# A change to a kernel

A Trainium2 kernel in raw Bass. Each change is traced through the code before it is run; then its result is given, and at the end why.

## The inputs

From the reference program:

~~~python
kernel_name = 'mk_conv_seq_d2_conv_nchw96_r2_7472c2'
~~~

The reference program's inputs, by name, type and shape:

~~~text
x: float32 [8, 48, 96, 96]
L0_conv_w_f: float32 [192, 96, 3, 3]
L0_conv_b_f: float32 [192]
L0_conv_w_b: float32 [192, 96, 3, 3]
L0_conv_b_b: float32 [192]
L0_conv_w_proj: float32 [48, 96]
L0_conv_gamma: float32 [48]
L0_conv_beta: float32 [48]
L1_conv_w_pw1: float32 [288, 48]
L1_conv_bn1_g: float32 [288]
L1_conv_bn1_b: float32 [288]
L1_conv_bn1_m: float32 [288]
L1_conv_bn1_v: float32 [288]
L1_conv_w_dw: float32 [288, 1, 3, 3]
L1_conv_bnd_g: float32 [288]
L1_conv_bnd_b: float32 [288]
L1_conv_bnd_m: float32 [288]
L1_conv_bnd_v: float32 [288]
L1_conv_w_pw2: float32 [48, 288]
L1_conv_bn2_g: float32 [48]
L1_conv_bn2_b: float32 [48]
L1_conv_bn2_m: float32 [48]
L1_conv_bn2_v: float32 [48]
L1_conv_w_mask: float32 [1, 48]
L1_conv_b_mask: float32 [1]
L1_conv_w_sal: float32 [288, 48]
L1_conv_b_sal: float32 [288]
~~~

## The kernel

This version passes the check below. Parts that the changes do not touch are left out, as marked.

~~~python
from contextlib import ExitStack
import numpy as np
import concourse.bass as bass
from concourse import mybir
F32 = mybir.dt.float32
F32R = mybir.dt.float32r
I32 = mybir.dt.int32
ACT = mybir.ActivationFunctionType
ALU = mybir.AluOpType
AX = mybir.AxisListType
B, C, H, W = 8, 48, 96, 96
HB = B // 2
HC = 48
HID = 288
P = 128
LO, HI = 0, 64
PX = H * W
NH = HB * W
WP = W + 2
HG = 96
NG = HID // HG
TOPK = 144
EPS = 1e-5
S1, T1, TAP, SD, TD, W2, NPAR = 0, 1, 2, 11, 12, 13, 64
UNITS = 3
UC = 64
PE_TAPS = [0, 1]
ACT_TAPS = [2, 3]
DVE_TAPS = [4, 5, 6, 7, 8]
CH = 8
CPX = CH * W
NCH = H // CH
AGAIN = 6
X1_PART = 16 * W
CONSTS = 3 * P + HG + 2 * UNITS * UC
PKR = 2 * UNITS * P
PKF = UNITS * P + UNITS * len(PE_TAPS) * P + UNITS * 13 + 2
PK_DIAG = UNITS * P
PK_PAR = PK_DIAG + UNITS * len(PE_TAPS) * P
PK_S2 = PK_PAR + UNITS * 13
KINDS = ((0, 1), (1, 4), (4, 7))
def at_least(eng, sem, value):
    if not isinstance(value, int) or value > 0:
# ... lines 44 to 287 stand in the diff
    with ExitStack() as ctx:
        def sem(name):
            return ctx.enter_context(nc.semaphore(name))
        wp = ctx.enter_context(nc.sbuf_tensor("wp", [P, 64], F32))
        h_in = [ctx.enter_context(nc.sbuf_tensor(f"h_in{n}", [P, ROWS, B, W], F32)) for n in range(BUFS)]
        ps = ctx.enter_context(nc.psum_tensor("proj", [P, TURN, 512], F32))
        wp_loaded, gaps_zero = sem("wp_loaded"), sem("gaps_zero")
        h_loaded = [sem(f"h_loaded{n}") for n in range(BUFS)]
        row_summed, row_kept, row_measured = sem("row_summed"), sem("row_kept"), sem("row_measured")
        block = ctx.enter_context(nc.Block())
        @block.sync
        def _(sp):
            sp.dma_start(wp[:], w_proj).then_inc(wp_loaded, 16)
            def body(i, first):
                for n in range(BUFS):
                    if first:
                        sp.wait_ge(gaps_zero, n + 1)
                    r = TURN * i + ROWS * n
                    at_least(sp, row_summed, r - TURN + ROWS)
                    for d in range(2):
                        sp.dma_start(h_in[n][64 * d:64 * d + HC], h_rows[BUFS * i + n, d]).then_inc(h_loaded[n], 16)
            body(0, True)
            with sp.Fori(1, H // TURN) as i:
                body(i, False)
        @block.tensor
        def _(pe):
            pe.wait_ge(wp_loaded, 16)
            def body(i, first):
                for k in range(TURN):
                    if k % ROWS == 0:
                        pe.wait_ge(h_loaded[k // ROWS], 32 * i + 32)
                    at_least(pe, row_kept, TURN * (i - 1) + k + 1)
                    for half in range(2):
                        mm = nc.tensor.matmul(ps[64 * half:64 * half + 64, k, 0:NH], wp[:],
                                              h_in[k // ROWS][:, k % ROWS, HB * half:HB * half + HB, :],
                                              start=True, stop=True)
                    mm.then_inc(row_summed, 1)
            body(0, True)
            with pe.Fori(1, H // TURN) as i:
                body(i, False)
        @block.scalar
        def _(act):
            with act.Fori(0, H // TURN) as i:
                for k in range(TURN):
                    act.wait_ge(row_summed, TURN * i + k + 1)
                    nc.scalar.activation(y[:, :, bass.ds(TURN * i + k, 1), :],
                                         ps[:, k, 0:NH].rearrange("p (b r w) -> p b r w", b=HB, r=1),
                                         ACT.Identity).then_inc(row_kept, 1)
        @block.vector
        def _(dve):
            for n in range(BUFS):
                nc.vector.memset(h_in[n][:], 0.0).then_inc(gaps_zero, 1)
            with dve.Fori(0, H // TURN) as i:
                for k in range(TURN):
                    dve.wait_ge(row_kept, TURN * i + k + 1)
                    nc.vector.bn_stats(stats[:, bass.ds((TURN * i + k) * 6, 6)],
                                       y[:, :, bass.ds(TURN * i + k, 1), :]).then_inc(row_measured, 1)
            dve.wait_ge(row_measured, H)
PACKS_STORED = (32 * (HB // 2), 32 * (HB // 2 + 1))
STORES = (8, 12, 7)
assert sum(STORES) * X1_PART == HB * PX + AGAIN * CPX
def store_x1(sp, y, x1_lanes, x1_stored, i):
    part = i % (HB * PX // X1_PART)
    sp.dma_start(x1_lanes[:, i * X1_PART:(i + 1) * X1_PART],
                 y[0:HI + C].rearrange("p b r w -> p (b r w)")[:, part * X1_PART:(part + 1) * X1_PART]
                 ).then_inc(x1_stored, 16)
def residual(nc, y, stats, consts, norms, x_lanes, x1_lanes, sums, folded, x1_stored, prefetch):
    PART = X1_PART
    PARTS = HB * PX // PART
    BUFS = 3
    with ExitStack() as ctx:
        def sb(name, shape, dt=F32):
            return ctx.enter_context(nc.sbuf_tensor(name, shape, dt))
        def sem(name):
            return ctx.enter_context(nc.semaphore(name))
        pairing = sb("pairing", [P, P])
        nv = sb("nv", [P, 4, 8])
        half_stat = sb("half_stat", [P, 2])
        moments = sb("moments", [P, 2])
        root = sb("root", [P, 8])
        ratio = sb("ratio", [P, 8])
        tmp = sb("tmp", [P, 8])
        x_in = [sb(f"x_in{n}", [P, PART]) for n in range(BUFS)]
        part_sums = sb("part_sums", [P, PARTS])
        ps = ctx.enter_context(nc.psum_tensor("moment_ps", [P, 2], F32))
        pairing_loaded, nv_loaded, x_gaps = sem("pairing_loaded"), sem("nv_loaded"), sem("x_gaps")
        x_loaded = [sem(f"x2_loaded{n}") for n in range(BUFS)]
        step, averaged, rooted, relued, added = (sem(n) for n in ("step", "averaged", "rooted", "relued", "added"))
        block = ctx.enter_context(nc.Block())
        @block.sync
        def _(sp):
            sp.dma_start(pairing[:], consts[:, 0:P]).then_inc(pairing_loaded, 16)
            sp.dma_start(nv[:], norms).then_inc(nv_loaded, 16)
            def load(i, n):
                for half in range(2):
                    sp.dma_start(x_in[n][64 * half:64 * half + C],
                                 x_lanes[half, :, bass.ds((BUFS * i + n) * PART, PART)]).then_inc(x_loaded[n], 16)
# ... lines 385 to 401 left out
        def _(act):
# ... lines 403 to 405 left out
            with act.Fori(0, PARTS // BUFS) as i:
                for n in range(BUFS):
                    at = y[:].rearrange("p b r w -> p (b r w)")[:, bass.ds((BUFS * i + n) * PART, PART)]
                    nc.scalar.activation(at, at, ACT.Relu, bias=folded[:, 1, 7:8],
                                         scale=folded[:, 0, 7:8]).then_inc(relued, 1)
        @block.vector
        def _(dve):
            for n in range(BUFS):
                nc.vector.memset(x_in[n][:], 0.0).then_inc(x_gaps, 1)
            count = [0]
            def then(ins):
                count[0] += 1
                ins.then_inc(step, 1)
                dve.wait_ge(step, count[0])
            then(nc.vector.bn_aggr(half_stat[:], stats[:]))
            then(nc.vector.tensor_copy(moments[:, 0:1], half_stat[:, 0:1]))
            then(nc.vector.scalar_tensor_tensor(moments[:, 1:2], half_stat[:, 0:1], half_stat[:, 0:1],
                                                half_stat[:, 1:2], ALU.mult, ALU.add))
# ... lines 424 to 428 left out
            nc.vector.tensor_scalar(ratio[:, 0:1], half_stat[:, 0:1], half_stat[:, 0:1], -1.0, ALU.mult,
                                    ALU.mult).then_inc(x_gaps, 1)
            dve.wait_ge(x_gaps, BUFS + 2)
            then(nc.vector.tensor_tensor(nv[:, 0, 7:8], ratio[:, 0:1], half_stat[:, 1:2], ALU.add))
            then(nc.vector.tensor_scalar(tmp[:], nv[:, 0, :], EPS, None, ALU.add))
            dve.wait_ge(rooted, 1)
            then(nc.vector.reciprocal(ratio[:], root[:]))
            then(nc.vector.tensor_tensor(ratio[:], ratio[:], tmp[:], ALU.mult))
            then(nc.vector.tensor_tensor(ratio[:], ratio[:], root[:], ALU.add))
            then(nc.vector.tensor_scalar(root[:], ratio[:], 0.5, None, ALU.mult))
            then(nc.vector.reciprocal(ratio[:], root[:]))
            then(nc.vector.tensor_tensor(folded[:, 0, :], ratio[:], nv[:, 1, :], ALU.mult))
            nc.vector.tensor_tensor(tmp[:], folded[:, 0, :], nv[:, 3, :], ALU.mult).then_inc(x_gaps, 1)
            dve.wait_ge(x_gaps, BUFS + 3)
            then(nc.vector.tensor_tensor(folded[:, 1, :], nv[:, 2, :], tmp[:], ALU.subtract))
            with dve.Fori(0, PARTS // BUFS) as i:
                for n in range(BUFS):
                    dve.wait_ge(relued, BUFS * i + n + 1)
                    dve.wait_ge(x_loaded[n], 32 * i + 32)
                    at = y[:].rearrange("p b r w -> p (b r w)")[:, bass.ds((BUFS * i + n) * PART, PART)]
                    nc.vector.scalar_tensor_tensor(at, at, 1.0, x_in[n][:], ALU.mult, ALU.add,
                                                   accum_out=part_sums[:, bass.ds(BUFS * i + n, 1)]).then_inc(added, 1)
            dve.wait_ge(added, PARTS)
            then(nc.vector.tensor_reduce(sums[:], part_sums[:].rearrange("p (b n) -> p b n", b=HB), AX.X, ALU.add))
def selection(nc, sums, folded, cst, ws, bs, par, loaded, place, passes, y, x1_lanes, x1_stored):
    with ExitStack() as ctx:
        def sb(name, shape, dt=F32):
            return ctx.enter_context(nc.sbuf_tensor(name, shape, dt))
        def sem(name):
            return ctx.enter_context(nc.semaphore(name))
        ident, ones = cst[:, P:2 * P], cst[:, 2 * P:3 * P]
        before = cst[:, 3 * P:3 * P + HG]
        sal = sb("sal", [HG, NG, B])
        spread = [sb(f"spread{n}", [HG, NG, HG]) for n in range(2)]
        above = sb("above", [HG, NG, B])
        chosen = sb("chosen", [HG, NG, B])
        scratch = sb("scratch", [HG, NG, HID])
        most = sb("most", [HG, 1])
        ps_s = ctx.enter_context(nc.psum_tensor("ps_s", [P, NG, B], F32))
        ps_b = [ctx.enter_context(nc.psum_tensor(f"ps_b{n}", [P, 512], F32)) for n in range(2)]
        ps_p = ctx.enter_context(nc.psum_tensor("ps_p", [P, NG, B], F32))
        ps_t = ctx.enter_context(nc.psum_tensor("ps_t", [P, B], F32))
        dve_did, pe_did, act_did = (sem(n) for n in ("dve_did", "pe_did", "act_did"))
# ... lines 472 to 479 left out
        def _(dve):
# ... lines 481 to 485 left out
            dve.wait_ge(loaded, 80)
# ... lines 487 to 490 left out
            def spread_out(b):
                for g in range(NG):
                    do(nc.vector.tensor_scalar(spread[b % 2][:, g, :], ident[0:HG, 0:HG], sal[:, g, b:b + 1], None,
# ... lines 494 to 496 left out
            for b in range(B):
                if b + 1 < B:
                    spread_out(b + 1)
                dve.wait_ge(pe_did, marks_pe("spread", b))
# ... lines 501 to 521 left out
        def _(pe):
            def did(mm, name):
                mm.then_inc(pe_did, 1)
                t[0] += 1
                assert t[0] == marks_pe(*name), name
            pe.wait_ge(loaded, 80)
            for g in range(NG):
                for half in range(2):
                    mm = nc.tensor.matmul(ps_s[0:HG, g, HB * half:HB * half + HB], ws[:, half, g, :], sums[:],
# ... lines 531 to 533 left out
            for b in range(B):
                pe.wait_ge(dve_did, marks["spread", b])
# ... lines 536 to 540 left out
            first = True
            for g in range(NG):
                for k in range(g + 1):
                    nc.tensor.matmul(ps_p[0:HG, g, :], (before if k == g else ones)[0:HG, 0:HG], chosen[:, k, :],
                                     start=first, stop=(g == NG - 1 and k == g), skip_group_check=True)
                    first = False
            for g in range(NG):
                mm = nc.tensor.matmul(ps_t[0:HG, :], ones[0:HG, 0:HG], chosen[:, g, :], start=(g == 0), stop=(g == NG - 1))
# ... lines 549 to 556 left out
def gather(nc, q, cst, par, w1, place, folded, pack_r, pack_f, packs_r, packs_f, stored, passes, y, x1_lanes,
           x1_stored):
    with ExitStack() as ctx:
        def sem(name):
            return ctx.enter_context(nc.semaphore(f"{name}_{q}"))
# ... lines 562 to 565 left out
        ps_w = [ctx.enter_context(nc.psum_tensor(f"ps_w{q}{n}", [P, 512], F32)) for n in range(2)]
        ps_q = [ctx.enter_context(nc.psum_tensor(f"ps_q{q}{n}", [P, 512], F32)) for n in range(2)]
        cleared, onehot_ready, gathered, copied, low_ready, packed = (
            sem(n) for n in ("cleared", "onehot_ready", "gathered", "copied", "low_ready", "packed"))
        before = [q * PACKS_STORED[n] for n in range(2)]
# ... lines 571 to 579 left out
        def _(sp):
            def program():
                def store(at, n):
                    sp.dma_start(packs_r[at], pack_r[n][:].bitcast(F32)).then_inc(stored[n], 16)
                    sp.dma_start(packs_f[at], pack_f[n][:]).then_inc(stored[n], 16)
# ... lines 585 to 599 left out
        def _(pe):
            def program():
                for pair in range(HB):
# ... lines 603 to 605 left out
                    for half in range(2):
                        lanes = slice(64 * half, 64 * half + 64)
# ... lines 608 to 610 left out
                        for u in range(UNITS):
                            for g in range(NG):
                                mm = nc.tensor.matmul(ps_q[n][lanes, u * NPAR:(u + 1) * NPAR],
                                                      onehot[n][half][:, g, u * UC:(u + 1) * UC], par[:, g, :],
                                                      start=(g == 0), stop=(g == NG - 1), skip_group_check=True)
                    mm.then_inc(gathered, 1)
            guarded(pe, program)
        @block.scalar
        def _(act):
            def program():
                for pair in range(HB):
                    n = pair % 2
                    act.wait_ge(copied, pair + 1)
                    for u in range(UNITS):
                        for k, tap in enumerate(PE_TAPS):
                            at = PK_DIAG + (u * len(PE_TAPS) + k) * P
                            col = PK_PAR + u * 13 + TAP + tap
# ... lines 628 to 632 left out
        def _(dve):
            def program():
                for n in range(2):
                    if q == 0:
                        nc.vector.memset(pack_r[n][:].bitcast(F32), 0.0)
                        clear = nc.vector.memset(pack_f[n][:], 0.0)
                    else:
                        dve.wait_ge(stored[n], before[n])
                        clear = nc.vector.memset(pack_f[n][:, PK_S2 + 1:PK_S2 + 2], 0.0)
                clear.then_inc(cleared, 1)
# ... lines 643 to 655 left out
                for pair in range(HB):
# ... lines 657 to 663 left out
                    src = ps_w[n][:, 0:UNITS * UC].rearrange("p (u r) -> p u r", u=UNITS)
                    got = ps_q[n][:, 0:UNITS * NPAR].rearrange("p (u m) -> p u m", u=UNITS)
                    for half in range(2):
                        lanes = slice(64 * half, 64 * half + 64)
# ... lines 668 to 672 left out
                    for half in range(2):
                        lanes = slice(64 * half, 64 * half + 64)
# ... lines 675 to 678 left out
def bottleneck(nc, w_mask, b_mask, x1_lanes, out_lanes, packs_r, packs_f, passes, packs_stored):
    AHEAD = 3
    NT = len(DVE_TAPS)
    with ExitStack() as ctx:
        def sb(name, shape, dt=F32):
            return ctx.enter_context(nc.sbuf_tensor(name, shape, dt))
        def sem(name):
            return ctx.enter_context(nc.semaphore(name))
# ... lines 687 to 693 left out
        base = [sb(f"base{n}", [P, CPX]) for n in range(3)]
# ... lines 695 to 704 left out
        ps1 = [ctx.enter_context(nc.psum_tensor(f"ps1_{n}", [P, 2, 512], F32)) for n in range(2)]
        psd = ctx.enter_context(nc.psum_tensor("psd", [P, 2, 512], F32))
        ps2 = ctx.enter_context(nc.psum_tensor("ps2", [P, 2, 512], F32))
        gaps_clear = sem("gaps_clear")
        mask_loaded, wm_split, borders = sem("mask_loaded"), sem("wm_split"), sem("borders")
        pack_in = [sem(f"pack_in{n}") for n in range(2)]
        x1_in = [sem(f"x1_in{n}") for n in range(3)]
        base_in = [sem(f"base_in{n}") for n in range(3)]
        out_stored = [sem(f"out_stored{n}") for n in range(3)]
        xh_done, xl_done, logits_done, z_done, zm_done, out_done = (
            sem(n) for n in ("xh_done", "xl_done", "logits_done", "z_done", "zm_done", "out_done"))
        pw1_done = sem("pw1_done")
        relu1_done, taps_done, psd_read, chain, acc_done, prod_done, pair_sum, full_done, relu2_done, pw2_done = (
            sem(n) for n in ("relu1_done", "taps_done", "psd_read", "chain", "acc_done", "prod_done", "pair_sum",
                             "full_done", "relu2_done", "pw2_done"))
        above_done, below_done = sem("above_done"), sem("below_done")
# ... lines 721 to 751 left out
        def _(sp):
            for n in range(3):
                sp.sem_inc(out_stored[n], 16)
            for k in range(5):
# ... lines 756 to 767 left out
                sp.dma_start(x1[k % 3][0:HI + C], x1_lanes[:, k * CPX:(k + 1) * CPX]).then_inc(x1_in[k % 3], 16)
            sp.wait_ge(gaps_clear, 6)
            npass = sp.value_load(passes[0:1, 0:1], min_val=1, max_val=2)
            def one_pass(q):
# ... lines 772 to 774 left out
                def load_x1(pair, Ci, k, n):
                    sp.wait_ge(xl_done, Ci - 2)
                    sp.dma_start(x1[n][0:HI + C], x1_lanes[:, cols(pair, k)]).then_inc(x1_in[n], 16)
                def load_base(pair, Ci, k, n):
                    sp.wait_ge(out_done, Ci - 2)
                    sp.dma_start(base[n][0:HI + C], before[:, cols(pair, k)]).then_inc(base_in[n], 16)
# ... lines 781 to 811 left out
        def _(pe):
# ... lines 813 to 817 left out
            def pw1(Ci, n, pp, u):
# ... lines 819 to 829 left out
                for m in range(2):
                    for i, (w, v) in enumerate(((hi, xh[n]), (hi, xl[n]), (lo, xh[n]))):
                        mm = nc.tensor.matmul(ps1[u % 2][:, m, 0:NH], w, v[:, m * NH:(m + 1) * NH],
                                              start=(i == 0), stop=(i == 2))
                mm.then_inc(pw1_done, 1)
            def taps(Ci, slot, pp, j):
# ... lines 836 to 838 left out
                for m in range(2):
                    for i, tap in enumerate(PE_TAPS):
                        at = PK_DIAG + (j * len(PE_TAPS) + i) * P
                        mm = nc.tensor.matmul(psd[:, m, 0:NH], pk_f[pp][:, at:at + P], window(j, slot, tap)[:, m],
                                              start=(i == 0), stop=(i == len(PE_TAPS) - 1))
                mm.then_inc(taps_done, 1)
            def pw2(Ci, pp, j):
# ... lines 846 to 848 left out
                for m in range(2):
                    mm = nc.tensor.matmul(ps2[:, m, 0:NH], pk_f[pp][:, j * P:(j + 1) * P], h2[j][:, m * NH:(m + 1) * NH],
# ... lines 851 to 878 left out
        def _(act):
# ... lines 880 to 888 left out
            def high(Ci, n, loads):
# ... lines 890 to 904 left out
            def halo(Ci, n, edge=False):
                prev = (n + 2) % 3
                act.wait_ge(relu1_done, 3 * Ci + 3)
                last, first = h1[:, :, prev, CH, 1:1 + W], h1[:, :, n, 1, 1:1 + W]
                if edge:
                    last = first = zeros[:, :, 0:W]
# ... lines 911 to 1053 left out
def build(nc, x_steps, x_lanes, w_gates, w_kinds, w_proj, norms, consts, w_sal, b_sal, hid, w_pw1, w_mask, b_mask, out):
# ... lines 1055 to 1059 left out
    with ExitStack() as ctx:
        def sb(name, shape, dt=F32):
            return ctx.enter_context(nc.sbuf_tensor(name, shape, dt))
# ... lines 1063 to 1069 left out
        with ExitStack() as own:
# ... lines 1071 to 1073 left out
            cst = own.enter_context(nc.sbuf_tensor("cst", [P, CONSTS], F32))
# ... lines 1075 to 1077 left out
            ws = own.enter_context(nc.sbuf_tensor("ws", [P, 2, NG, HG], F32))
            bs = own.enter_context(nc.sbuf_tensor("bs", [HG, NG], F32))
            loaded = own.enter_context(nc.semaphore("selection_loaded"))
# ... lines 1081 to 1089 left out
def kernel(x, L0_conv_w_f, L0_conv_b_f, L0_conv_w_b, L0_conv_b_b, L0_conv_w_proj, L0_conv_gamma, L0_conv_beta,
# ... lines 1091 to 1098 left out
    def halves(a):
        out = np.zeros((P,) + a.shape[1:], np.float32)
        out[LO:LO + C] = a
        out[HI:HI + C] = a
        return out
    w_gates = np.zeros((P, 7, 2, 2, P), np.float32)
# ... lines 1105 to 1121 left out
    w_gates = w_gates.reshape(P, 7, 4, P)
    w_kinds = np.zeros((P, 2, 2), np.float32)
    w_kinds[0:96, 0, 0] = 1.0
    w_kinds[97, 0, 0] = 1.0
# ... lines 1126 to 1132 left out
    for kind, (one, mid, two) in enumerate(((L1_conv_bn1_v, L1_conv_bnd_v, L1_conv_bn2_v),
                                            (L1_conv_bn1_g, L1_conv_bnd_g, L1_conv_bn2_g),
                                            (L1_conv_bn1_b, L1_conv_bnd_b, L1_conv_bn2_b),
                                            (L1_conv_bn1_m, L1_conv_bnd_m, L1_conv_bn2_m))):
# ... lines 1137 to 1144 left out
        for other in range(2):
# ... lines 1146 to 1168 left out
    x_steps = np.zeros((H, HI + C, B, W), np.float32)
# ... lines 1170 to 1184 left out
~~~

## The check

Each version is built for the chip and then run in the instruction-level simulator with its race detector on. The run must end, and the outputs must be finite and agree with the reference within bounds. A version can fail by a data race, a semaphore race, a deadlock, NaN or inf, wrong values, a read of memory that it has not written, or a refusal by the build. The simulator fills memory that was never written with NaN and refuses most reads of bytes that still belong to an earlier tile.

## Change 1, to the kernel above

~~~diff
--- before.py
+++ after.py
@@ -44,244 +44,288 @@
         eng.wait_ge(sem, value)
 def recurrence(nc, x_steps, w_gates, w_kinds, h_rows):
     STEPS = H
-    PASSES = 7
+    SETS = 8
     FULL = B * WP
-    AHEAD_X = 2
+    XC = 16
+    XR = C - XC
+    KEEP = 40.0
     with ExitStack() as ctx:
         def sb(name, shape, dt=F32):
             return ctx.enter_context(nc.sbuf_tensor(name, shape, dt))
         def sem(name):
             return ctx.enter_context(nc.semaphore(name))
-        kinds = sb("kinds", [P, 2, 2])
-        w_raw = sb("w_raw", [P, PASSES, 4, P])
-        w_high = sb("w_high", [P, PASSES, 4, P], F32R)
-        w_part = sb("w_part", [P, 4, 4, P])
-        w_low = sb("w_low", [P, 4, 4, P], F32R)
-        spread = [[sb(f"spread{d}{e}", [P, B, WP], F32R) for e in range(2)] for d in range(2)]
-        single = [[sb(f"single{d}{e}", [P, B, WP], F32R) for e in range(2)] for d in range(2)]
-        double = [[sb(f"double{d}{e}", [P, B, WP], F32R) for e in range(2)] for d in range(2)]
-        x_raw = sb("x_raw", [P, 2, B, W])
-        x_parts = [sb(f"x_parts{e}", [P, 2, B, WP], F32R) for e in range(2)]
-        sig_i, sig_f, tanh_g, sig_o, i_g, f_c, cell, tanh_c = (
+        minus = sb("minus", [P, 1])
+        bias = sb("bias", [P, 4, 2])
+        w_raw = sb("w_raw", [P, SETS, 2, P])
+        w_high = sb("w_high", [P, SETS, 2, P], F32R)
+        w_low = sb("w_low", [P, SETS, 2, P], F32R)
+        state = [sb(f"state{e}", [P, 2, B, WP], F32R) for e in range(2)]
+        x_high = [sb(f"x_high{e}", [P, B, WP], F32R) for e in range(2)]
+        x_both = [sb(f"x_both{e}", [P, B, WP], F32R) for e in range(2)]
+        x_taps = [sb(f"x_taps{e}", [P, B, WP], F32R) for e in range(2)]
+        x_raw = [sb(f"x_raw{e}", [P, B, W]) for e in range(2)]
+        sig_i, sig_f, tanh_g, i_g, f_c, cell, tanh_c = (
             [sb(f"{n}{p}", [P, HB, W]) for p in range(2)]
-            for n in ("sig_i", "sig_f", "tanh_g", "sig_o", "i_g", "f_c", "cell", "tanh_c"))
+            for n in ("sig_i", "sig_f", "tanh_g", "i_g", "f_c", "cell", "tanh_c"))
+        sig_o = [sb(f"sig_o{e}", [P, B, W]) for e in range(2)]
         h_new = [sb(f"h_new{e}", [P, B, W]) for e in range(2)]
-        gates = [ctx.enter_context(nc.psum_tensor(f"gates{k}", [P, 2, 512], F32)) for k in range(4)]
-        w_loaded = [sem(f"w_loaded{n}") for n in range(3)]
-        kinds_loaded, w_high_ready, w_part_ready, w_ready = (
-            sem(n) for n in ("kinds_loaded", "w_high_ready", "w_part_ready", "w_ready"))
+        gates = [[ctx.enter_context(nc.psum_tensor(f"gates{p}{d}", [P, 2, 512], F32)) for d in range(2)] for p in range(2)]
+        w_loaded = [sem(f"w_loaded{n}") for n in range(2)]
+        w_clear, w_high_ready, w_low_ready = sem("w_clear"), sem("w_high_ready"), sem("w_low_ready")
+        minus_loaded, bias_loaded = sem("minus_loaded"), sem("bias_loaded")
         raw_in = [sem(f"raw_in{e}") for e in range(2)]
-        x_in = [[sem(f"x_in{d}{e}") for e in range(2)] for d in range(2)]
+        taps_in = [sem(f"taps_in{e}") for e in range(2)]
+        first_in = sem("first_in")
+        next_in = [sem(f"next_in{e}") for e in range(2)]
         h_stored = [sem(f"h_stored{e}") for e in range(2)]
-        parts_clear, zeroed, odd_zeroed, gates_zero = (
-            sem(n) for n in ("parts_clear", "zeroed", "odd_zeroed", "gates_zero"))
-        x_high, x_low = sem("x_high"), sem("x_low")
-        if_summed, go_summed, if_ready, tg_ready, so_ready = (
-            sem(n) for n in ("if_summed", "go_summed", "if_ready", "tg_ready", "so_ready"))
-        single_ready, double_ready, lo_ready = (sem(n) for n in ("single_ready", "double_ready", "lo_ready"))
-        fc_ready, ig_ready, cell_ready, tc_ready, h_ready = (
-            sem(n) for n in ("fc_ready", "ig_ready", "cell_ready", "tc_ready", "h_ready"))
+        dve_clear, pool_clear, cell_clear = sem("dve_clear"), sem("pool_clear"), sem("cell_clear")
+        x_ready, x_used = sem("x_ready"), sem("x_used")
+        if_summed = [sem(f"if_summed{d}") for d in range(2)]
+        go_summed = [sem(f"go_summed{d}") for d in range(2)]
+        sf_ready, tg_ready, so_ready, tc_ready = (sem(n) for n in ("sf_ready", "tg_ready", "so_ready", "tc_ready"))
+        fc_ready, ig_ready, cell_ready, h_ready = (sem(n) for n in ("fc_ready", "ig_ready", "cell_ready", "h_ready"))
+        hi_ready, lo_ready = sem("hi_ready"), sem("lo_ready")
         def halves(p):
             return slice(HB * p, HB * p + HB)
         def lanes(d):
             return slice(HI * d, HI * d + HC)
-        BOTH = slice(0, HI + HC)
         block = ctx.enter_context(nc.Block())
         def turns(eng, body):
             body(0, True, False)
             with eng.Fori(1, STEPS // 2 - 1) as i:
                 body(i, False, False)
             body(STEPS // 2 - 1, False, True)
+        def load_weights(eng, d):
+            def src(row, lanes_by, count, tap, taps):
+                a = w_gates[row:row + 1, 1 + tap, 2 * d:2 * d + 2, :]
+                return bass.AP(tensor=a.tensor, offset=a.offset, ap=[[lanes_by * 28 * P, count]] + taps + [[1, 2 * P]])
+            each = [[4 * P, 3]]
+            base = HI * d
+            even, last = 48 + 2 * XC, 112
+            eng.dma_start(w_raw[base:base + HC, 0:3], src(0, 1, HC, 0, each)).then_inc(w_loaded[d], 16)
+            eng.dma_start(w_raw[base + HC:base + HI, 0:3], src(48, 2, XC, 0, each)).then_inc(w_loaded[d], 16)
+            for n in range(2):
+                lane = base + 32 * n
+                eng.dma_start(w_raw[lane:lane + 16, 3:6], src(even, 2, 16, 0, each)).then_inc(w_loaded[d], 16)
+                eng.dma_start(w_raw[lane + 16:lane + 32, 3:6], src(last, 1, 16, 0, each)).then_inc(w_loaded[d], 16)
+            both = [[4 * P, 2]]
+            eng.dma_start(w_raw[base:base + 32, 6], src(even, 2, 16, 0, both)).then_inc(w_loaded[d], 16)
+            eng.dma_start(w_raw[base + 32:base + 64, 6], src(last, 1, 16, 0, both)).then_inc(w_loaded[d], 16)
+            eng.dma_start(w_raw[base:base + 16, 7], src(even, 2, 16, 2, [])).then_inc(w_loaded[d], 16)
+            eng.dma_start(w_raw[base + 16:base + 32, 7], src(last, 1, 16, 2, [])).then_inc(w_loaded[d], 16)
+        def load_bias(eng):
+            a = w_gates[96:97, 0, :, 0:HC]
+            for n in range(2):
+                column = bass.AP(tensor=a.tensor, offset=a.offset, ap=[[1, HC], [P, 4], [HI, 2], [1, 1]])
+                eng.dma_start(bias[HI * n:HI * n + HC], column, allow_slow_non_contiguous=True).then_inc(bias_loaded, 16)
         @block.sync
         def _(sp):
             def load_raw(t, e):
-                sp.dma_start(x_raw[BOTH, e], x_steps[t]).then_inc(raw_in[e], 16)
-            def load_x(t, e):
-                sp.wait_ge(x_low, t + 1)
                 for d in range(2):
-                    at_least(sp, go_summed, 4 * t - 5 + d)
-                    def flat(a):
-                        return a.bitcast(F32).rearrange("p b w -> p (b w)")
-                    def parts(c0, c1):
-                        return x_parts[e][HI * d + c0:HI * d + c1].bitcast(F32).rearrange("p s b w -> p s (b w)")
-                    high = parts(0, 32)
-                    taps = bass.AP(tensor=high.tensor, offset=high.offset, ap=[[2 * FULL, 32], [1, 3], [1, FULL - 2]])
-                    for to, src in ((flat(spread[d][e][0:96])[:, 0:FULL - 2], taps),
-                                    (flat(single[d][e][48:112]), high),
-                                    (flat(single[d][e][112:128]), parts(32, 48)[:, 0]),
-                                    (flat(double[d][e][48:64]), parts(32, 40)),
-                                    (flat(double[d][e][112:128]), parts(40, 48))):
-                        sp.dma_start(to, src).then_inc(x_in[d][e], 16)
+                    a = x_steps[t, HI * d + XC:HI * d + C]
+                    twice = bass.AP(tensor=a.tensor, offset=a.offset, ap=[[0, 2], [B * W, XR], [1, B * W]])
+                    sp.dma_start(x_raw[e][HI * d:HI * d + HI].rearrange("p b w -> p (b w)"), twice).then_inc(raw_in[e], 16)
+            def load_next(t, e):
+                for d in range(2):
+                    sp.dma_start(sig_o[e][HI * d + HC:HI * d + HI], x_steps[t, HI * d:HI * d + XC]).then_inc(next_in[e], 16)
+            def shift(e):
+                for d in range(2):
+                    a = x_high[e][HI * d:HI * d + XR].bitcast(F32).rearrange("p b w -> p (b w)")
+                    two = bass.AP(tensor=a.tensor, offset=a.offset, ap=[[FULL, XR], [1, 2], [1, FULL - 2]])
+                    to = x_taps[e][HI * d:HI * d + HI].bitcast(F32).rearrange("p b w -> p (b w)")[:, 0:FULL - 2]
+                    sp.dma_start(to, two).then_inc(taps_in[e], 16)
             def store_h(i, e):
-                sp.wait_ge(h_ready, 4 * i + 2 * e + 2)
                 for d in range(2):
                     two = i if d == 0 else i * -1 + (H // 2 - 1)
                     sp.dma_start(h_rows[two, d, :, e if d == 0 else 1 - e], h_new[e][lanes(d)]).then_inc(h_stored[e], 16)
             load_raw(0, 0)
-            for n, (a, b) in enumerate(KINDS):
-                sp.dma_start(w_raw[:, a:b], w_gates[:, a:b]).then_inc(w_loaded[n], 16)
-                if n == 0:
-                    sp.dma_start(kinds[:], w_kinds).then_inc(kinds_loaded, 16)
+            sp.wait_ge(dve_clear, 1)
+            for d in range(2):
+                sp.dma_start(h_new[1][HI * d + HC:HI * d + HI], x_steps[0, HI * d:HI * d + XC]).then_inc(first_in, 16)
+                a = w_kinds[0:1, 1, 0:1]
+                ones = bass.AP(tensor=a.tensor, offset=a.offset, ap=[[4, 32], [1, 1]])
+                sp.dma_start(minus[HI * d + 32:HI * d + 64], ones, allow_slow_non_contiguous=True).then_inc(minus_loaded, 16)
+            sp.wait_ge(w_clear, 1)
+            load_weights(sp, 0)
             load_raw(1, 1)
-            sp.wait_ge(zeroed, 8)
-            load_x(0, 0)
-            sp.wait_ge(odd_zeroed, 4)
+            for e in range(2):
+                load_next(1 + e, e)
+            for e in range(2):
+                sp.wait_ge(x_ready, 2 * e + 1)
+                shift(e)
             def body(i, first, last):
                 for e in range(2):
                     t = 2 * i + e
                     if not last:
-                        load_raw(t + AHEAD_X, e)
-                    if not (last and e == 1):
-                        load_x(t + 1, 1 - e)
-                    if e == 1:
-                        store_h(i, 0)
-                    elif not first:
-                        store_h(i - 1, 1)
+                        sp.wait_ge(x_ready, 2 * t + 2)
+                        load_raw(t + 2, e)
+                    if not (first and e == 0):
+                        sp.wait_ge(h_ready, 2 * t)
+                        store_h(i - 1 + e, 1 - e)
+                        if not last:
+                            load_next(t + 2, 1 - e)
+                    if not last:
+                        sp.wait_ge(x_ready, 2 * t + 5)
+                        shift(e)
             turns(sp, body)
+            sp.wait_ge(h_ready, 2 * STEPS)
             store_h(STEPS // 2 - 1, 1)
             for e in range(2):
                 sp.wait_ge(h_stored[e], 32 * STEPS // 2)
         @block.tensor
         def _(pe):
-            pe.wait_ge(zeroed, 8)
+            pe.wait_ge(w_high_ready, 1)
+            pe.wait_ge(w_low_ready, 1)
+            def product(p, d, m, w, n, moving, start=False, stop=False):
+                own = slice(HI * d, HI * d + HI)
+                return nc.tensor.matmul(gates[p][d][:, m, 0:NH], w[own, n, m, :], moving[own], start=start, stop=stop)
             def body(i, first, last):
-                for k in range(8):
-                    e, p, d = k // 4, k % 4 // 2, k % 2
-                    t, s = 2 * i + e, 8 * i + k
-                    if p == 0:
-                        pe.wait_ge(x_in[d][e], 80 * (i + 1))
-                    at_least(pe, so_ready, s - 3)
-                    for m in range(2):
-                        for n in range(PASSES):
-                            if first and k == 0 and m == 0 and n in (0, 1):
-                                pe.wait_ge(w_ready, n + 1)
-                            if first and k == 0 and m == 0 and n == 4:
-                                pe.wait_ge(w_high_ready, 3)
-                            if m == 0 and n == 1:
-                                at_least(pe, single_ready, s - 3)
-                            if m == 0 and n == 4:
-                                at_least(pe, double_ready, s - 3)
-                                at_least(pe, lo_ready, s - 3)
-                            moving, tap = ((spread, 0) if n == 0 else (single, n - 1) if n < 4 else (double, n - 4))
-                            mm = nc.tensor.matmul(gates[k % 4][:, m, 0:NH], (w_high if n >= 4 else w_low)[:, n, 2 * d + m, :],
-                                                  moving[d][e][:, halves(p), tap:tap + W],
-                                                  start=(n == 0), stop=(n == PASSES - 1))
-                        mm.then_inc(go_summed if m else if_summed, 1)
+                for e in range(2):
+                    for p in range(2):
+                        t = 2 * i + e
+                        q = 2 * t + p
+                        if p == 0:
+                            pe.wait_ge(x_ready, 2 * t + 2)
+                            pe.wait_ge(taps_in[e], 32 * (i + 1))
+                        at_least(pe, so_ready, q - 1)
+                        b = halves(p)
+                        for n in (3, 4, 5, 6, 7):
+                            if n < 6:
+                                w, x = w_high, x_both[e][:, b, n - 3:n - 3 + W]
+                            elif n == 6:
+                                w, x = w_low, x_taps[e][:, b, 0:W]
+                            else:
+                                w, x = w_low, x_high[e][:, b, 2:2 + W]
+                            for m in range(2):
+                                for d in range(2):
+                                    mm = product(p, d, m, w, n, x, start=(n == 3))
+                        if p == 1:
+                            mm.then_inc(x_used, 1)
+                        pe.wait_ge(hi_ready, q + 1)
+                        for m in range(2):
+                            for w in (w_high, w_low):
+                                for tap in range(3):
+                                    for d in range(2):
+                                        product(p, d, m, w, tap, state[e][:, 0, b, tap:tap + W])
+                            if m == 0:
+                                pe.wait_ge(lo_ready, q + 1)
+                            for tap in range(3):
+                                for d in range(2):
+                                    mm = product(p, d, m, w_high, tap, state[e][:, 1, b, tap:tap + W], stop=(tap == 2))
+                                    if tap == 2:
+                                        mm.then_inc(go_summed[d] if m else if_summed[d], 1)
             turns(pe, body)
         @block.scalar
         def _(act):
-            for n, (a, b) in enumerate(KINDS):
-                act.wait_ge(w_loaded[n], 16)
-                nc.scalar.activation(w_high[:, a:b], w_raw[:, a:b], ACT.Copy).then_inc(w_high_ready, 1)
-            act.wait_ge(gates_zero, 10)
+            act.wait_ge(w_clear, 1)
+            load_weights(act, 1)
+            load_bias(act)
+            for d in range(2):
+                act.wait_ge(w_loaded[d], 160)
+            nc.scalar.activation(w_high[:], w_raw[:], ACT.Copy).then_inc(w_high_ready, 1)
+            act.wait_ge(bias_loaded, 32)
+            act.wait_ge(pool_clear, 4)
+            def gate(out, p, d, m, col, func):
+                at = slice(HI * d, HI * d + HC)
+                return nc.scalar.activation(out[at], gates[p][d][col:col + HC, m, 0:NH].rearrange("p (b w) -> p b w", b=HB), func,
+                                            bias=bias[at, 2 * d + m, col // HI:col // HI + 1])
             def body(i, first, last):
-                for k in range(8):
-                    p, d = k % 4 // 2, k % 2
-                    s = 8 * i + k
-                    g = gates[k % 4]
-                    act.wait_ge(if_summed, s + 1)
-                    nc.scalar.activation(sig_i[p][lanes(d)], g[0:HC, 0, 0:NH], ACT.Sigmoid)
-                    nc.scalar.activation(sig_f[p][lanes(d)], g[HI:HI + HC, 0, 0:NH], ACT.Sigmoid).then_inc(if_ready, 1)
-                    act.wait_ge(go_summed, s + 1)
-                    nc.scalar.activation(tanh_g[p][lanes(d)], g[0:HC, 1, 0:NH], ACT.Tanh).then_inc(tg_ready, 1)
-                    nc.scalar.activation(sig_o[p][lanes(d)], g[HI:HI + HC, 1, 0:NH], ACT.Sigmoid).then_inc(so_ready, 1)
-                    if d == 1:
-                        q = 4 * i + k // 2
+                for e in range(2):
+                    for p in range(2):
+                        q = 4 * i + 2 * e + p
+                        for d in range(2):
+                            act.wait_ge(if_summed[d], q + 1)
+                            gate(sig_f[p], p, d, 0, HI, ACT.Sigmoid).then_inc(sf_ready, 1)
+                        for d in range(2):
+                            gate(sig_i[p], p, d, 0, 0, ACT.Sigmoid)
+                        for d in range(2):
+                            act.wait_ge(go_summed[d], q + 1)
+                            gate(tanh_g[p], p, d, 1, 0, ACT.Tanh).then_inc(tg_ready, 1)
+                        for d in range(2):
+                            o = gate(sig_o[e][:, halves(p)], p, d, 1, HI, ACT.Sigmoid)
+                        o.then_inc(so_ready, 1)
                         act.wait_ge(cell_ready, q + 1)
-                        nc.scalar.activation(tanh_c[p][BOTH], cell[p][BOTH], ACT.Tanh).then_inc(tc_ready, 1)
+                        nc.scalar.activation(tanh_c[p][:], cell[p][:], ACT.Tanh).then_inc(tc_ready, 1)
             turns(act, body)
         @block.vector
         def _(dve):
+            nc.vector.memset(minus[:], 0.0)
+            nc.vector.memset(h_new[1][:], 0.0).then_inc(dve_clear, 1)
+            nc.vector.memset(w_raw[:, 7], 0.0).then_inc(w_clear, 1)
             for e in range(2):
-                nc.vector.memset(x_parts[e][:, :, :, 0:1].bitcast(F32), 0.0).then_inc(parts_clear, 1)
-                nc.vector.memset(x_parts[e][:, :, :, 1 + W:WP].bitcast(F32), 0.0).then_inc(parts_clear, 1)
-            for d in range(2):
-                nc.vector.memset(single[d][0][:].bitcast(F32), 0.0).then_inc(zeroed, 1)
-                nc.vector.memset(double[d][0][:].bitcast(F32), 0.0).then_inc(zeroed, 1)
-            dve.wait_ge(parts_clear, 4)
-            def high_x(e, loaded, moved):
+                for edge in (0, 1 + W):
+                    nc.vector.memset(x_high[e][:, :, edge:edge + 1].bitcast(F32), 0.0)
+                    nc.vector.memset(x_both[e][:, :, edge:edge + 1].bitcast(F32), 0.0)
+                    clear = nc.vector.memset(state[e][:, :, :, edge:edge + 1].bitcast(F32), 0.0)
+            clear.then_inc(dve_clear, 1)
+            dve.wait_ge(dve_clear, 2)
+            def prepare(u, e, loaded):
                 dve.wait_ge(raw_in[e], loaded)
-                for d in range(2):
-                    at_least(dve, x_in[d][e], moved)
-                nc.vector.tensor_copy(x_parts[e][BOTH, 0, :, 1:1 + W], x_raw[BOTH, e]).then_inc(x_high, 1)
-            def low_first_x(e):
-                dve.wait_ge(x_high, e + 1)
-                nc.vector.tensor_tensor(x_parts[e][BOTH, 1, :, 1:1 + W], x_raw[BOTH, e],
-                                        x_parts[e][BOTH, 0, :, 1:1 + W], ALU.subtract).then_inc(x_low, 1)
-            high_x(0, 16, 0)
-            low_first_x(0)
-            dve.wait_ge(kinds_loaded, 16)
-            for n, (a, b) in enumerate(KINDS[:2]):
-                dve.wait_ge(w_high_ready, n + 1)
-                nc.vector.tensor_scalar(w_part[:, a:b], w_high[:, a:b].bitcast(F32), kinds[:, 1, n:n + 1], None,
-                                        ALU.mult).then_inc(w_part_ready, 1)
-                dve.wait_ge(w_part_ready, n + 1)
-                nc.vector.scalar_tensor_tensor(w_low[:, a:b], w_raw[:, a:b], kinds[:, 0, n:n + 1], w_part[:, a:b],
-                                               ALU.mult, ALU.add).then_inc(w_ready, 1)
-            dve.wait_ge(gates_zero, 10)
+                nc.vector.tensor_copy(x_high[e][:, :, 1:1 + W], x_raw[e][:]).then_inc(x_ready, 1)
+                dve.wait_ge(x_ready, 2 * u + 1)
+                nc.vector.scalar_tensor_tensor(x_both[e][:, :, 1:1 + W], x_high[e][:, :, 1:1 + W].bitcast(F32), minus[:, 0:1],
+                                               x_raw[e][:], ALU.mult, ALU.add).then_inc(x_ready, 1)
+            def split(q, e, p):
+                b = halves(p)
+                nc.vector.tensor_copy(state[1 - e][:, 0, b, 1:1 + W], h_new[e][:, b]).then_inc(hi_ready, 1)
+                dve.wait_ge(hi_ready, q + 3)
+                nc.vector.tensor_tensor(state[1 - e][:, 1, b, 1:1 + W], h_new[e][:, b],
+                                        state[1 - e][:, 0, b, 1:1 + W].bitcast(F32), ALU.subtract).then_inc(lo_ready, 1)
+            dve.wait_ge(minus_loaded, 32)
+            prepare(0, 0, 32)
+            dve.wait_ge(first_in, 32)
+            for p in range(2):
+                split(p - 2, 1, p)
+            dve.wait_ge(w_high_ready, 1)
+            nc.vector.tensor_tensor(w_low[:], w_raw[:], w_high[:].bitcast(F32), ALU.subtract).then_inc(w_low_ready, 1)
+            prepare(1, 1, 32)
+            dve.wait_ge(pool_clear, 4)
+            dve.wait_ge(cell_clear, 6)
             def body(i, first, last):
-                for k in range(0, 8, 2):
-                    e, p = k // 4, k % 4 // 2
-                    t, s, q = 2 * i + e, 8 * i + k, 4 * i + k // 2
-                    if p == 0 and not last:
-                        high_x(e, 16 * (i + 2), 80 * (i + 1))
-                    dve.wait_ge(if_ready, s + 2)
-                    at_least(dve, cell_ready, q - 1)
-                    nc.vector.tensor_tensor(f_c[p][BOTH], sig_f[p][BOTH], cell[p][BOTH], ALU.mult).then_inc(fc_ready, 1)
-                    dve.wait_ge(tg_ready, s + 2)
-                    nc.vector.tensor_tensor(i_g[p][BOTH], sig_i[p][BOTH], tanh_g[p][BOTH], ALU.mult).then_inc(ig_ready, 1)
-                    dve.wait_ge(fc_ready, q + 1)
-                    dve.wait_ge(ig_ready, q + 1)
-                    nc.vector.tensor_tensor(cell[p][BOTH], f_c[p][BOTH], i_g[p][BOTH], ALU.add).then_inc(cell_ready, 1)
-                    dve.wait_ge(tc_ready, q + 1)
-                    dve.wait_ge(so_ready, s + 2)
-                    at_least(dve, h_stored[e], 32 * i)
-                    at_least(dve, lo_ready, s - 6)
-                    nc.vector.tensor_tensor(h_new[e][BOTH, halves(p)], sig_o[p][BOTH], tanh_c[p][BOTH], ALU.mult).then_inc(h_ready, 1)
-                    dve.wait_ge(h_ready, q + 1)
-                    for d in range(2):
-                        nc.vector.tensor_copy(single[d][1 - e][0:HC, halves(p), 1:1 + W],
-                                              h_new[e][lanes(d), halves(p)]).then_inc(single_ready, 1)
-                        nc.vector.tensor_copy(double[d][1 - e][lanes(d), halves(p), 1:1 + W],
-                                              h_new[e][lanes(d), halves(p)]).then_inc(double_ready, 1)
-            high_x(1, 16, 0)
-            low_first_x(1)
-            dve.wait_ge(odd_zeroed, 4)
+                for e in range(2):
+                    for p in range(2):
+                        t = 2 * i + e
+                        q = 2 * t + p
+                        dve.wait_ge(sf_ready, 2 * q + 2)
+                        if not (first and e == 0):
+                            dve.wait_ge(cell_ready, q - 1)
+                        nc.vector.tensor_tensor(f_c[p][:], sig_f[p][:], cell[p][:], ALU.mult).then_inc(fc_ready, 1)
+                        if p == 1 and not last:
+                            dve.wait_ge(x_used, t + 1)
+                            prepare(t + 2, e, 32 * (i + 2))
+                        dve.wait_ge(tg_ready, 2 * q + 2)
+                        nc.vector.tensor_tensor(i_g[p][:], sig_i[p][:], tanh_g[p][:], ALU.mult).then_inc(ig_ready, 1)
+                        dve.wait_ge(fc_ready, q + 1)
+                        dve.wait_ge(ig_ready, q + 1)
+                        nc.vector.tensor_tensor(cell[p][:], f_c[p][:], i_g[p][:], ALU.add).then_inc(cell_ready, 1)
+                        dve.wait_ge(tc_ready, q + 1)
+                        dve.wait_ge(so_ready, q + 1)
+                        if p == 0:
+                            if not (last and e == 1):
+                                dve.wait_ge(next_in[e], 32 * (i + 1))
+                            at_least(dve, h_stored[e], 32 * i)
+                        nc.vector.tensor_tensor(h_new[e][:, halves(p)], sig_o[e][:, halves(p)], tanh_c[p][:],
+                                                ALU.mult).then_inc(h_ready, 1)
+                        dve.wait_ge(h_ready, q + 1)
+                        if not (last and e == 1):
+                            split(q, e, p)
             turns(dve, body)
         @block.gpsimd
         def _(pool):
+            for p in range(2):
+                nc.gpsimd.memset(cell[p][:], 0.0).then_inc(cell_clear, 1)
+            pool.wait_ge(cell_clear, 2)
             for d in range(2):
-                nc.gpsimd.memset(double[d][1][:].bitcast(F32), 0.0).then_inc(odd_zeroed, 1)
-                nc.gpsimd.memset(single[d][1][:].bitcast(F32), 0.0).then_inc(odd_zeroed, 1)
-            pool.wait_ge(odd_zeroed, 4)
+                rest = slice(HI * d + HC - 16, HI * d + HI)
+                for p in range(2):
+                    nc.gpsimd.memset(sig_i[p][rest], 0.0)
+                    nc.gpsimd.memset(tanh_g[p][rest], 0.0)
+                    nc.gpsimd.memset(sig_f[p][rest], 1.0)
+                    nc.gpsimd.memset(cell[p][rest], KEEP).then_inc(pool_clear, 1)
+            pool.wait_ge(pool_clear, 4)
             for d in range(2):
-                for e in range(2):
-                    nc.gpsimd.memset(spread[d][e][96:128].bitcast(F32), 1.0).then_inc(zeroed, 1)
-            pool.wait_ge(zeroed, 8)
-            for p in range(2):
-                nc.gpsimd.memset(cell[p][:], 0.0).then_inc(gates_zero, 1)
-            pool.wait_ge(gates_zero, 2)
-            for a in (sig_i, sig_f, tanh_g, sig_o):
                 for p in range(2):
-                    nc.gpsimd.memset(a[p][32:64], 0.0).then_inc(gates_zero, 1)
-            pool.wait_ge(gates_zero, 10)
-            def body(i, first, last):
-                for k in range(8):
-                    e, p, d = k // 4, k % 4 // 2, k % 2
-                    s = 8 * i + k
-                    if k % 4 == 0 and not last:
-                        b = 2 * i + e + AHEAD_X
-                        pool.wait_ge(x_high, b + 1)
-                        at_least(pool, lo_ready, s)
-                        nc.gpsimd.tensor_tensor(x_parts[e][BOTH, 1, :, 1:1 + W], x_raw[BOTH, e],
-                                                x_parts[e][BOTH, 0, :, 1:1 + W], ALU.subtract).then_inc(x_low, 1)
-                        pool.wait_ge(x_low, b + 1)
-                    pool.wait_ge(double_ready, s + 1)
-                    at_least(pool, lo_ready, s)
-                    own, other = lanes(d), lanes(1 - d)
-                    nc.gpsimd.tensor_tensor(double[d][1 - e][other, halves(p), 1:1 + W], h_new[e][own, halves(p)],
-                                            double[d][1 - e][own, halves(p), 1:1 + W], ALU.subtract).then_inc(lo_ready, 1)
-            turns(pool, body)
+                    nc.gpsimd.memset(cell[p][HI * d + HC - 16:HI * d + HC], 0.0).then_inc(cell_clear, 1)
 def projection(nc, h_rows, w_proj, y, stats):
     ROWS, BUFS = 2, 4
     TURN = ROWS * BUFS
~~~

### Trace

1. The hunk, in order.
- It rewrites `recurrence`: `SETS = 8`, `XC = 16`, `XR = 32`, `KEEP = 40.0`.
- Tiles: `minus`, `bias`, smaller `w_*`, `state`, `x_high`, `x_both`, `x_taps`, `x_raw`, `sig_o` at full batch.
- PSUM: `gates[p][d]`, four tensors of two banks.
- Semaphores: new `taps_in`, `next_in`, `first_in`, `x_ready`, `x_used`, `hi_ready`, `sf_ready`, and per-direction `if_summed`/`go_summed`.
- SP, PE, ACT, DVE and Pool programs are all replaced; Pool now only does memsets.

2. Space. PSUM is 2*2*2 = 8 banks, exactly full. In SBUF the weights fall to 3*8192 bytes, and the twelve `spread`/`single`/`double` tiles (37632 bytes) are replaced by about 31 KB of `state`, `x_high`, `x_both` and `x_taps`. `sig_o` doubles its size, but `w_part` is gone. The total shrinks.

3. Weight rows. The old layout put h in rows 0..47, x channel c<32 high in row 48+2c, and channel c>=32 in row 112+c-32. `even = 80` with step 2 gives channels 16..31; `last = 112` gives 32..47. `src(48, 2, XC, ...)` gives channels 0..15 for lanes 48..63. Sets 3..5 repeat channels 16..47 in both 32-lane blocks, matching the `[0, 2]` repeat in `load_raw`. The row step 28*P equals 7*4*128. DMAs per direction are 2+4+2+2 = 10, so 160, as waited.

4. Set 6: the destination lane is 2c+tap, from `[[56P,16],[4P,2],[1,2P]]`. `shift` uses `[[FULL, XR], [1, 2], [1, FULL - 2]]`, so its lane is also 2c+tap. PE reads up to 7*98+95 = 781, and 782 elements are written: it fits. Set 7 covers lanes 0..31 only. The other lanes are cleared by `memset(w_raw[:, 7], 0.0)`, and both loaders wait for `w_clear`.

5. Arithmetic. `x_both` = x_high*minus + x_raw. `minus` is 0 in lanes 0..31 and `w_kinds[0..31, 1, 0]` in lanes 32..63. The line setting that entry is left out; the old formula `w_raw*k0 + w_high*k1` with k0 = 1 on rows 0..95 needs -1 to make low weights for `spread`. So the lanes hold high and low x. Sum: w_high*(xh+xl) + w_low*xh, with the same three products for h. Nothing is missing except low*low. The bias comes from row 96 of set 0, columns 128*(2d+m)+64*half, in the order `gate` indexes it. The line filling row 96 is also left out; the old bias lanes of ones fit it.

6. Do lanes 48..63 survive the cell? Pool sets sig_f 1, sig_i 0, tanh_g 0, cell 40 on lanes 32..63 and 96..127, then clears cell on 32..47 and 96..111. So f_c = 40, i_g = 0, cell stays 40, tanh gives 1, and h_new there equals sig_o, the next x. `pool_clear` reaches 4 and `cell_clear` 2+4 = 6, as waited. ACT writes lanes 0..47 only after `pool_clear` 4. Full-width reads therefore find written bytes.

7. Loading the next x. Step 0 uses x_1 in sig_o[0], step 1 uses x_2 in sig_o[1]; both are preloaded. At body t, SP waits `h_ready, 2 * t` and loads x_{t+2} into sig_o[1-e], last read at step t-1. Middle trip i=5, e=0, t=10: h_ready 20 means steps 0..9 are multiplied; sig_o[1] gets x_12 for step 11. Its wait is 32*6: the preload plus loads at i=1..5 make six. At t=93 x_95 goes to sig_o[0] for step 94. Step 95 does not wait and uses finite stale lanes that nobody stores.

8. State indices. The initial splits with q = -2, -1 give hi_ready 1, 2; PE waits q+1. `split(q)` waits q+3 and feeds q+2. Does it overwrite state[1-e] still being read? Its last reader is PE at q-2. DVE has already waited `so_ready, q + 1`, which ACT raises after both `go_summed` reach q+1, behind every older matmul. That is closed.

9. x buffers. `prepare(t+2)` writes x_high[e] and x_both[e] after `x_used, t + 1`, raised on the last n=7 matmul of p=1. x_high is also read by the `shift` DMA: PE waited on `taps_in[e]` before that x_used, so the DMA had landed. `shift(e)` in body t waits x_ready 2t+5, the copy of prepare(t+2), hence after x_used. x_raw[e] is reloaded after x_ready 2t+2. raw_in for t=2 is 64 = 32*(0+2). The rounds on `raw_in`, `taps_in` and `next_in` never overlap, since each later issue depends on the earlier wait.

10. Is there a cycle? In step t, DVE p=1 needs x_used t+1. PE needs hi_ready 2t+1 for q=2t, so_ready 2t, and taps of step t. All come from earlier work. raw_in needs SP's load in body t, placed before its h_ready wait; SP arrives after x_ready 2(t-1)+5, from step t-1. `h_stored[e] >= 32*i` needs the store of t-2, issued in body t-1 after h_ready 2(t-1). The preamble: SP's x_ready 3 needs ACT's weights, whose loads are already issued. No cycle appears. The ends also match: 46 middle trips, and the last store follows h_ready 192.

11. PSUM. Banks are indexed (p,d,m). PE restarts (p,*,*) after `so_ready, q - 1`, when ACT has read q-2. ACT reads m=0 after its `if_summed[d]`; PE then writes only m=1 or the other d. The Trainium skill, on TensorE tiling, warns that two row tiles must not write one bank together: d fixes both the row tile (0 or 64) and the bank, so they never meet. The start flag is on n==3 once per bank, and the stop on the last tap.

12. ACT and DVE reuse. sig_f[p], sig_i[p], tanh_g[p] at q are rewritten after ACT's wait for cell_ready q, later than the q-2 reads. tanh_c[p] is rewritten after cell_ready q+1, past h_ready q-1. cell[p] is updated after `tc_ready` of q-2. f_c waits `cell_ready, q - 1`; q=0,1 are guarded by cell_clear 6. The unsignalled memsets of `minus` and the edges precede a signalled one on the strict-FIFO VectorE queue.

13. Operand forms. Reshaping DMAs such as [64, 782] from [32, 2, 782] have the form of the old [96, N] from [32, 3, N]. `bias` comes from a 4-dim pattern whose middle dims merge to 8. F32R matmuls now have K=64 starting at partition 64, a legal row start. `load_raw` rebuilds an AP from `a.offset` while t depends on a loop register; whether the offset carries the register is builder behaviour that no printed line shows.

14. Weighing. No race, cycle or unwritten read was found. The riskiest new access is the x DMA into sig_o beside the gates, closed by `sp.wait_ge(h_ready, 2 * t)` and `dve.wait_ge(next_in[e], 32 * (i + 1))`. What remains open is the build's view of the dynamic AP and the 64-row tiles, and the constants in omitted lines. The forecast is a pass.

Verdict before the run: it passes the check (chance of passing: 80 in 100).

### Result

The version passed the check. It also gave the right result on a Trainium2 chip.

## Why change 1 passed

A near version failed with a data race:

~~~text
RaceCondition: Serialization hazard (Pool instruction with Q7 core 0 writing SBUF partitions 32-47 then Pool instruction with Q7 core 2 writing SBUF partitions 32-47): the earlier instruction is Pool instruction #13 and engine Pool is only synchronized with Pool instructions through #4 when the current instruction issues; two Q7 cores both reading, or both writing, the same 16 SBUF partitions at the same time can corrupt data and hang the Pool engine (seen on trn2 hardware). Make the Pool engine wait for the earlier instruction's completion before it issues the current one.
Earlier instruction:
[cut]
~~~

From that version to this one (the hunks that bear on the fault; 2 others are left out):

~~~diff
--- before.py
+++ after.py
@@ -250,7 +250,7 @@
         @block.vector
         def _(dve):
+            nc.vector.memset(minus[:], 0.0)
             nc.vector.memset(h_new[1][:], 0.0).then_inc(dve_clear, 1)
             nc.vector.memset(w_raw[:, 7], 0.0).then_inc(w_clear, 1)
-            nc.vector.memset(minus[:], 0.0)
             for e in range(2):
                 for edge in (0, 1 + W):
@@ -314,15 +314,17 @@
         def _(pool):
             for p in range(2):
-                for d in range(2):
-                    rest = slice(HI * d + 32, HI * d + 64)
-                    nc.gpsimd.memset(sig_i[p][rest], 0.0).then_inc(pool_clear, 1)
-                    nc.gpsimd.memset(tanh_g[p][rest], 0.0).then_inc(pool_clear, 1)
-                    nc.gpsimd.memset(sig_f[p][rest], 1.0).then_inc(pool_clear, 1)
-            for p in range(2):
-                nc.gpsimd.memset(cell[p][:], KEEP).then_inc(cell_clear, 1)
+                nc.gpsimd.memset(cell[p][:], 0.0).then_inc(cell_clear, 1)
             pool.wait_ge(cell_clear, 2)
-            for p in range(2):
-                for first in (LO, HI):
-                    nc.gpsimd.memset(cell[p][first:first + HC], 0.0).then_inc(cell_clear, 1)
+            for d in range(2):
+                rest = slice(HI * d + HC - 16, HI * d + HI)
+                for p in range(2):
+                    nc.gpsimd.memset(sig_i[p][rest], 0.0)
+                    nc.gpsimd.memset(tanh_g[p][rest], 0.0)
+                    nc.gpsimd.memset(sig_f[p][rest], 1.0)
+                    nc.gpsimd.memset(cell[p][rest], KEEP).then_inc(pool_clear, 1)
+            pool.wait_ge(pool_clear, 4)
+            for d in range(2):
+                for p in range(2):
+                    nc.gpsimd.memset(cell[p][HI * d + HC - 16:HI * d + HC], 0.0).then_inc(cell_clear, 1)
 def projection(nc, h_rows, w_proj, y, stats):
     ROWS, BUFS = 2, 4
~~~

The weak place is the start of the Pool program. Pool memsets starting at partition 0 and at partition 32 give the same partitions to different Q7 cores, even when they touch different tiles. The settled rule counts cores from the operand's start. `cell[p][:]` therefore puts partitions 32-47 on core 2, while `rest` for `d` = 0 puts them on core 0.

The near version issued the `rest` memsets of `sig_i`, `tanh_g` and `sig_f` and then `cell[p][:]` with no wait between. Its message names core 0, then core 2, both writing 32-47. Likely the pair is a `rest` memset and a full `cell` memset. A later wait on `cell_clear` could not separate them.

Here the two full memsets come first, and `pool.wait_ge(cell_clear, 2)` closes them off. Every later memset starts at 32 or 96 and spans at most 32 partitions, so cores 0 and 1 keep a fixed 16-partition block in each range. `pool.wait_ge(pool_clear, 4)` also orders the `KEEP` writes before the final clears.

The change also moves `memset(minus[:], 0.0)` ahead of the `dve_clear` increment that SP awaits before its DMA into `minus`. In the near version the memset followed that increment, so the DMA was unordered with it. The message shown does not report that pair.

The trace in hindsight. The forecast was right. Steps 7 to 11 carry it: x_12 reaching `sig_o[1]` with six rounds of 32, `hi_ready` waited at q+3, and banks split by `p`, `d` and `m` all recount. Step 6 counted `pool_clear` 4 and `cell_clear` 6 correctly, but did not ask which Q7 core serves partitions 32-47, the hazard the near version met; `pool.wait_ge(cell_clear, 2)` went unmentioned. Step 12 closed the `minus` memset by queue order before a signalled one, which holds. Step 5 rested on left-out lines for `w_kinds` and row 96, step 13 left open the register-held offset in `load_raw`, and step 14 the build's view of 64-row tiles; the pass and the right chip result settle these.

To carry over. When Pool initialisation mixes memsets that start at different partitions, map each operand's partitions to Q7 cores from its own start, across all tiles, and require a completion wait wherever two cores meet on the same 16 partitions.
